# Softplus stage of the selective-scan step: the exponential kept in the F2 PSUM bank, its correction term moved between engines, and the B/C projection rescheduled

A Trainium2 kernel in raw Bass, reviewed for correctness before it was run.

## The reference

~~~python
import numpy as np
import jax
import jax.numpy as jnp
def _softmax(x, axis=-1):
    return jax.nn.softmax(x, axis=axis)
def _gelu(x):
    return jax.nn.gelu(x, approximate=True)
def _silu(x):
    return jax.nn.silu(x)
def _sigmoid(x):
    return jax.nn.sigmoid(x)
def _layernorm(x, axis=-1, eps=1e-05):
    m = jnp.mean(x, axis=axis, keepdims=True)
    v = jnp.var(x, axis=axis, keepdims=True)
    return (x - m) / jnp.sqrt(v + eps)
def _scatter_add(tgt, idx, src, axis=0):
    return tgt.at[idx].add(src)
def _segment_sum(src, seg, n):
    return jax.ops.segment_sum(src, seg, n)
kernel_name = 'mk_conv_preact_d2_conv_nchw512_r4_bf2af3'
def setup_inputs(seed: int=0):
    np.random.seed(seed)
    _w = jnp.asarray
    def _rec_inputs():
        import jax
        import jax.numpy as jnp
        _gk = jax.random.key(seed)
        x = -0.0003929 + 0.9999 * jax.random.normal(jax.random.fold_in(_gk, 1), (8, 128, 16, 16), jnp.float32)
        return x
    x = _rec_inputs()
    def _L0_conv_setup():
        import jax, jax.numpy as jnp
        import numpy as np
        DIM = 128
        HEADS = 8
        HEAD_DIM = DIM // HEADS
        SCALE = HEAD_DIM ** (-0.5)
        B, H, W = (8, 16, 16)
        def rotate_every_two(x):
            x1 = x[..., ::2]
            x2 = x[..., 1::2]
            return jnp.stack([-x2, x1], axis=-1).reshape(x.shape)
        def theta_shift(x, sin, cos):
            return x * cos + rotate_every_two(x) * sin
        key = jax.random.key(seed)
        ks = jax.random.split(key, 6)
        N = H * W
        x = jax.random.normal(ks[0], (B, DIM, H, W), jnp.float32)
        sin = jax.random.uniform(ks[1], (N, HEAD_DIM), jnp.float32, minval=-1.0, maxval=1.0)
        cos = jax.random.uniform(ks[2], (N, HEAD_DIM), jnp.float32, minval=-1.0, maxval=1.0)
        w_qkvo = jax.random.normal(ks[3], (4 * DIM, DIM), jnp.float32) * DIM ** (-0.5)
        b_qkvo = jnp.zeros((4 * DIM,), jnp.float32)
        w_lepe = jax.random.normal(ks[4], (DIM, 1, 5, 5), jnp.float32) * 0.1
        b_lepe = jnp.zeros((DIM,), jnp.float32)
        w_proj = jax.random.normal(ks[5], (DIM, DIM), jnp.float32) * DIM ** (-0.5)
        b_proj = jnp.zeros((DIM,), jnp.float32)
        return dict(x=x, sin=sin, cos=cos, w_qkvo=w_qkvo, b_qkvo=b_qkvo, w_lepe=w_lepe, b_lepe=b_lepe, w_proj=w_proj, b_proj=b_proj)
    _L0_conv_all = _L0_conv_setup()
    _L0_conv_in = {k: v for k, v in _L0_conv_all.items() if k in ('sin', 'cos', 'w_qkvo', 'b_qkvo', 'w_lepe', 'b_lepe', 'w_proj', 'b_proj')}
    del _L0_conv_all
    def _L1_conv_setup():
        import jax, jax.numpy as jnp
        import numpy as np
        INPUT_DIM = 128
        OUTPUT_DIM = 128
        D_STATE = 16
        D_CONV = 4
        EXPAND = 2
        D_MODEL = INPUT_DIM // 4
        D_INNER = EXPAND * D_MODEL
        DT_RANK = (D_MODEL + 15) // 16
        def layernorm(x, w, b, eps=1e-05):
            mu = jnp.mean(x, axis=-1, keepdims=True)
            var = jnp.var(x, axis=-1, keepdims=True)
            return (x - mu) * jax.lax.rsqrt(var + eps) * w + b
        def selective_scan(u, delta, A, Bm, Cm, Dp):
            N, L, d = u.shape
            s = A.shape[1]
            def step(h, inp):
                u_t, d_t, B_t, C_t = inp
                h = jnp.exp(d_t[:, :, None] * A) * h + (d_t * u_t)[:, :, None] * B_t[:, None, :]
                y = jnp.einsum('nds,ns->nd', h, C_t)
                return (h, y)
            h0 = jnp.zeros((N, d, s), u.dtype)
            xs = (u.transpose(1, 0, 2), delta.transpose(1, 0, 2), Bm.transpose(1, 0, 2), Cm.transpose(1, 0, 2))
            _, ys = jax.lax.scan(step, h0, xs)
            return ys.transpose(1, 0, 2) + u * Dp
        def mamba(xc, W_in, conv_w, conv_b, W_x, W_dt, b_dt, A_log, Dp, W_out):
            d_inner = W_in.shape[0] // 2
            d_conv = conv_w.shape[-1]
            d_state = A_log.shape[1]
            dt_rank = W_dt.shape[1]
            xz = xc @ W_in.T
            xp, z = jnp.split(xz, 2, axis=-1)
            xt = xp.transpose(0, 2, 1)
            xt = jax.lax.conv_general_dilated(xt, conv_w, window_strides=(1,), padding=[(d_conv - 1, 0)], dimension_numbers=('NCH', 'OIH', 'NCH'), feature_group_count=d_inner)
            xt = jax.nn.silu(xt + conv_b[None, :, None])
            xs = xt.transpose(0, 2, 1)
            dbl = xs @ W_x.T
            dt = dbl[..., :dt_rank]
            Bm = dbl[..., dt_rank:dt_rank + d_state]
            Cm = dbl[..., dt_rank + d_state:]
            delta = jax.nn.softplus(dt @ W_dt.T + b_dt)
            A = -jnp.exp(A_log)
            y = selective_scan(xs, delta, A, Bm, Cm, Dp)
            y = y * jax.nn.silu(z)
            return y @ W_out.T
        key = jax.random.key(seed)
        ks = jax.random.split(key, 10)
        r = lambda k, s, sc=0.02: jax.random.normal(k, s, dtype=jnp.float32) * sc
        return {'x': jax.random.normal(ks[0], (8, INPUT_DIM, 16, 16), dtype=jnp.float32), 'norm_w': jnp.ones((INPUT_DIM,), jnp.float32), 'norm_b': jnp.zeros((INPUT_DIM,), jnp.float32), 'W_in': r(ks[1], (2 * D_INNER, D_MODEL)), 'conv_w': r(ks[2], (D_INNER, 1, D_CONV), 0.1), 'conv_b': jnp.zeros((D_INNER,), jnp.float32), 'W_x': r(ks[3], (DT_RANK + 2 * D_STATE, D_INNER)), 'W_dt': r(ks[4], (D_INNER, DT_RANK), 0.1), 'b_dt': r(ks[5], (D_INNER,), 0.5), 'A_log': jnp.log(jnp.broadcast_to(jnp.arange(1, D_STATE + 1, dtype=jnp.float32), (D_INNER, D_STATE))), 'D': jnp.ones((D_INNER,), jnp.float32), 'W_out': r(ks[6], (D_MODEL, D_INNER)), 'proj_w': r(ks[7], (OUTPUT_DIM, INPUT_DIM)), 'proj_b': jnp.zeros((OUTPUT_DIM,), jnp.float32), 'skip_scale': jnp.ones((1,), jnp.float32)}
    _L1_conv_all = _L1_conv_setup()
    _L1_conv_in = {k: v for k, v in _L1_conv_all.items() if k in ('norm_w', 'norm_b', 'W_in', 'conv_w', 'conv_b', 'W_x', 'W_dt', 'b_dt', 'A_log', 'D', 'W_out', 'proj_w', 'proj_b', 'skip_scale')}
    del _L1_conv_all
    return {'x': x, 'L0_conv_sin': _L0_conv_in['sin'], 'L0_conv_cos': _L0_conv_in['cos'], 'L0_conv_w_qkvo': _L0_conv_in['w_qkvo'], 'L0_conv_b_qkvo': _L0_conv_in['b_qkvo'], 'L0_conv_w_lepe': _L0_conv_in['w_lepe'], 'L0_conv_b_lepe': _L0_conv_in['b_lepe'], 'L0_conv_w_proj': _L0_conv_in['w_proj'], 'L0_conv_b_proj': _L0_conv_in['b_proj'], 'L1_conv_norm_w': _L1_conv_in['norm_w'], 'L1_conv_norm_b': _L1_conv_in['norm_b'], 'L1_conv_W_in': _L1_conv_in['W_in'], 'L1_conv_conv_w': _L1_conv_in['conv_w'], 'L1_conv_conv_b': _L1_conv_in['conv_b'], 'L1_conv_W_x': _L1_conv_in['W_x'], 'L1_conv_W_dt': _L1_conv_in['W_dt'], 'L1_conv_b_dt': _L1_conv_in['b_dt'], 'L1_conv_A_log': _L1_conv_in['A_log'], 'L1_conv_D': _L1_conv_in['D'], 'L1_conv_W_out': _L1_conv_in['W_out'], 'L1_conv_proj_w': _L1_conv_in['proj_w'], 'L1_conv_proj_b': _L1_conv_in['proj_b'], 'L1_conv_skip_scale': _L1_conv_in['skip_scale']}
def reference(x, L0_conv_sin, L0_conv_cos, L0_conv_w_qkvo, L0_conv_b_qkvo, L0_conv_w_lepe, L0_conv_b_lepe, L0_conv_w_proj, L0_conv_b_proj, L1_conv_norm_w, L1_conv_norm_b, L1_conv_W_in, L1_conv_conv_w, L1_conv_conv_b, L1_conv_W_x, L1_conv_W_dt, L1_conv_b_dt, L1_conv_A_log, L1_conv_D, L1_conv_W_out, L1_conv_proj_w, L1_conv_proj_b, L1_conv_skip_scale):
    import jax
    import jax.numpy as jnp
    def _L0_conv_ref(x, sin, cos, w_qkvo, b_qkvo, w_lepe, b_lepe, w_proj, b_proj):
        import jax, jax.numpy as jnp
        import numpy as np
        DIM = 128
        HEADS = 8
        HEAD_DIM = DIM // HEADS
        SCALE = HEAD_DIM ** (-0.5)
        B, H, W = (8, 16, 16)
        def rotate_every_two(x):
            x1 = x[..., ::2]
            x2 = x[..., 1::2]
            return jnp.stack([-x2, x1], axis=-1).reshape(x.shape)
        def theta_shift(x, sin, cos):
            return x * cos + rotate_every_two(x) * sin
        Bx, C, Hx, Wx = x.shape
        N = Hx * Wx
        qkvo = jnp.einsum('bchw,oc->bohw', x, w_qkvo) + b_qkvo[None, :, None, None]
        qkv = qkvo[:, :3 * DIM]
        o = qkvo[:, 3 * DIM:]
        v_sp = qkv[:, 2 * DIM:3 * DIM]
        lepe = jax.lax.conv_general_dilated(v_sp, w_lepe, window_strides=(1, 1), padding=((2, 2), (2, 2)), dimension_numbers=('NCHW', 'OIHW', 'NCHW'), feature_group_count=DIM) + b_lepe[None, :, None, None]
        qkv5 = qkv.reshape(Bx, 3, HEADS, HEAD_DIM, N).transpose(1, 0, 2, 4, 3)
        q, k, v = (qkv5[0], qkv5[1], qkv5[2])
        q = jax.nn.elu(q) + 1.0
        k = jax.nn.elu(k) + 1.0
        q_mean = q.mean(axis=-2, keepdims=True)
        eff = SCALE * jnp.einsum('bnod,bntd->bnot', q_mean, k)
        eff = jax.nn.softmax(eff, axis=-1).swapaxes(-1, -2)
        k = k * eff * N
        q_rope = theta_shift(q, sin, cos)
        k_rope = theta_shift(k, sin, cos)
        z = 1.0 / (jnp.einsum('bntd,bnod->bnto', q, k.mean(axis=-2, keepdims=True)) + 1e-06)
        inv_sqrt_n = N ** (-0.5)
        kv = jnp.einsum('bntd,bnte->bnde', k_rope * inv_sqrt_n, v * inv_sqrt_n)
        res = jnp.einsum('bntd,bnde->bnte', q_rope, kv) * z
        res = res.transpose(0, 1, 3, 2).reshape(Bx, DIM, Hx, Wx)
        res = res + lepe
        out = jnp.einsum('bchw,oc->bohw', res * o, w_proj) + b_proj[None, :, None, None]
        return out
    def _L1_conv_ref(x, norm_w, norm_b, W_in, conv_w, conv_b, W_x, W_dt, b_dt, A_log, D, W_out, proj_w, proj_b, skip_scale):
        import jax, jax.numpy as jnp
        import numpy as np
        INPUT_DIM = 128
        OUTPUT_DIM = 128
        D_STATE = 16
        D_CONV = 4
        EXPAND = 2
        D_MODEL = INPUT_DIM // 4
        D_INNER = EXPAND * D_MODEL
        DT_RANK = (D_MODEL + 15) // 16
        def layernorm(x, w, b, eps=1e-05):
            mu = jnp.mean(x, axis=-1, keepdims=True)
            var = jnp.var(x, axis=-1, keepdims=True)
            return (x - mu) * jax.lax.rsqrt(var + eps) * w + b
        def selective_scan(u, delta, A, Bm, Cm, Dp):
            N, L, d = u.shape
            s = A.shape[1]
            def step(h, inp):
                u_t, d_t, B_t, C_t = inp
                h = jnp.exp(d_t[:, :, None] * A) * h + (d_t * u_t)[:, :, None] * B_t[:, None, :]
                y = jnp.einsum('nds,ns->nd', h, C_t)
                return (h, y)
            h0 = jnp.zeros((N, d, s), u.dtype)
            xs = (u.transpose(1, 0, 2), delta.transpose(1, 0, 2), Bm.transpose(1, 0, 2), Cm.transpose(1, 0, 2))
            _, ys = jax.lax.scan(step, h0, xs)
            return ys.transpose(1, 0, 2) + u * Dp
        def mamba(xc, W_in, conv_w, conv_b, W_x, W_dt, b_dt, A_log, Dp, W_out):
            d_inner = W_in.shape[0] // 2
            d_conv = conv_w.shape[-1]
            d_state = A_log.shape[1]
            dt_rank = W_dt.shape[1]
            xz = xc @ W_in.T
            xp, z = jnp.split(xz, 2, axis=-1)
            xt = xp.transpose(0, 2, 1)
            xt = jax.lax.conv_general_dilated(xt, conv_w, window_strides=(1,), padding=[(d_conv - 1, 0)], dimension_numbers=('NCH', 'OIH', 'NCH'), feature_group_count=d_inner)
            xt = jax.nn.silu(xt + conv_b[None, :, None])
            xs = xt.transpose(0, 2, 1)
            dbl = xs @ W_x.T
            dt = dbl[..., :dt_rank]
            Bm = dbl[..., dt_rank:dt_rank + d_state]
            Cm = dbl[..., dt_rank + d_state:]
            delta = jax.nn.softplus(dt @ W_dt.T + b_dt)
            A = -jnp.exp(A_log)
            y = selective_scan(xs, delta, A, Bm, Cm, Dp)
            y = y * jax.nn.silu(z)
            return y @ W_out.T
        B, C, H, W = x.shape
        L = H * W
        xf = x.reshape(B, C, L).transpose(0, 2, 1)
        xn = layernorm(xf, norm_w, norm_b)
        c4 = C // 4
        ch = jnp.stack(jnp.split(xn, 4, axis=2), axis=0)
        ch = ch.reshape(4 * B, L, c4)
        y = mamba(ch, W_in, conv_w, conv_b, W_x, W_dt, b_dt, A_log, D, W_out)
        y = y + skip_scale * ch
        y = y.reshape(4, B, L, c4).transpose(1, 2, 0, 3).reshape(B, L, C)
        y = layernorm(y, norm_w, norm_b)
        y = y @ proj_w.T + proj_b
        out = y.transpose(0, 2, 1).reshape(B, proj_w.shape[0], H, W)
        return out
    def _gn(v, G=32, eps=1e-05):
        B_, C_, H_, W_ = v.shape
        g = v.reshape(B_, G, C_ // G, H_, W_)
        m = jnp.mean(g, axis=(2, 3, 4), keepdims=True)
        s = jnp.var(g, axis=(2, 3, 4), keepdims=True)
        return ((g - m) / jnp.sqrt(s + eps)).reshape(v.shape)
    def _ln_c(v, eps=1e-06):
        m = jnp.mean(v, axis=1, keepdims=True)
        s = jnp.var(v, axis=1, keepdims=True)
        return (v - m) / jnp.sqrt(s + eps)
    def _ln_t(v, eps=1e-05):
        m = jnp.mean(v, axis=-1, keepdims=True)
        s = jnp.var(v, axis=-1, keepdims=True)
        return (v - m) / jnp.sqrt(s + eps)
    def _to_tokens(v):
        B_, C_, H_, W_ = v.shape
        return v.reshape(B_, C_, H_ * W_).transpose(0, 2, 1)
    def _from_tokens(t, like):
        B_, C_, H_, W_ = like.shape
        return t.transpose(0, 2, 1).reshape(B_, C_, H_, W_)
    x = x + _L0_conv_ref(_gn(x), L0_conv_sin, L0_conv_cos, L0_conv_w_qkvo, L0_conv_b_qkvo, L0_conv_w_lepe, L0_conv_b_lepe, L0_conv_w_proj, L0_conv_b_proj)
    x = x + _L1_conv_ref(_gn(x), L1_conv_norm_w, L1_conv_norm_b, L1_conv_W_in, L1_conv_conv_w, L1_conv_conv_b, L1_conv_W_x, L1_conv_W_dt, L1_conv_b_dt, L1_conv_A_log, L1_conv_D, L1_conv_W_out, L1_conv_proj_w, L1_conv_proj_b, L1_conv_skip_scale)
    return x
_drawn_inputs = setup_inputs
def setup_inputs(seed=0):
    import zlib
    import numpy as np
    out = dict(_drawn_inputs(seed))
    spreads = {'L0_conv_b_qkvo': (0.0, 0.1),
     'L0_conv_b_lepe': (0.0, 0.1),
     'L0_conv_b_proj': (0.0, 0.1),
     'L1_conv_norm_w': (1.0, 0.2),
     'L1_conv_norm_b': (0.0, 0.1),
     'L1_conv_conv_b': (0.0, 0.8),
     'L1_conv_D': (1.0, 0.6),
     'L1_conv_proj_b': (0.0, 0.1)}
    factors = {'L1_conv_W_in': 8.0,
     'L1_conv_conv_w': 8.0,
     'L1_conv_W_x': 8.0,
     'L1_conv_W_dt': 8.0,
     'L1_conv_b_dt': 8.0,
     'L1_conv_A_log': 8.0,
     'L1_conv_W_out': 8.0}
    for name, (base, spread) in spreads.items():
        noise = np.random.default_rng([zlib.crc32(name.encode()), seed]).standard_normal(out[name].shape)
        drawn = base * np.exp(spread * noise) if base else spread * noise
        out[name] = jnp.asarray(drawn.astype(out[name].dtype))
    for name, factor in factors.items():
        out[name] = (out[name] * factor).astype(out[name].dtype)
    return out
~~~

## The kernel before

This version passed the check below.

Parts that the change does not touch are left out, as marked.

~~~python
from contextlib import ExitStack
import concourse.bass as bass
from concourse import mybir
F32 = mybir.dt.float32
BF16 = mybir.dt.bfloat16
ALU = mybir.AluOpType
ACT = mybir.ActivationFunctionType
AX_X = mybir.AxisListType.X
P = 128
B, C, H, W = 8, 128, 16, 16
T = H * W
HEADS, HD = 8, 16
Q, CM = 4, 32
DI, DS, DCONV, DTR = 64, 16, 4, 2
GROUPS, DD = 8, 8
KS, PAD = 5, 2
WP = W + 2 * PAD
PATCH = ((0, 0), (0, 1), (0, 3), (1, 3))
PLACES = ((0, 0), (0, 1), (1, -1), (1, 1), (2, 0), (3, -1), (3, 1), (4, 0))
ROUNDS = len(PLACES)
SHIFTS = [y * WP + x for y, x in PATCH]
GN_EPS = LN_EPS = 1e-5
LOADS = 4
# ... lines 24 to 34 left out
CC, CC_COLS = columns([("group", P), ("eps", 1), ("ident", P), ("head", P), ("headq", P), ("rot", P), ("groupsum", P),
                       ("center", P), ("mean", P), ("half", P), ("zeps", 1), ("pick", 4 * P), ("place", P),
                       ("ident32", CM)])
def block_kernel(nc, x, w0, w1, cc, out):
    with ExitStack() as ctx:
        def sb(name, shape, dt=F32):
            return ctx.enter_context(nc.sbuf_tensor(name, shape, dt))
        sems = {}
        def S(name):
            if name not in sems:
                sems[name] = ctx.enter_context(nc.semaphore(name))
            return sems[name]
        X = sb("X", [P, B, T])
        W0s, W1s, CCs = sb("W0s", [P, W0_COLS]), sb("W1s", [P, W1_COLS]), sb("CCs", [P, CC_COLS])
        gst, gmv, gin = sb("gst", [P, B, 6]), sb("gmv", [P, B, 2]), sb("gin", [P, B, 2])
        gavg, gnv, gln, grs, gsq = (sb(n, [P, B, w]) for n, w in
                                    (("gavg", 2), ("gnv", 1), ("gln", 1), ("grs", 1), ("gsq", 1)))
        wpatch = sb("wpatch", [P, Q * ROUNDS, CM])
        wtap = sb("wtap", [P, DI])
        wdt = sb("wdt", [P, P])
        negA0, negA = sb("negA0", [P, GROUPS]), sb("negA", [P, GROUPS])
        bout = sb("bout", [P, 1])
        cwout = sb("cwout", [P, 2, P])
        dsel = sb("dsel", [P, 4, CM])
        xg0, e_qk, r_qk = sb("xg0", [P, T]), sb("e_qk", [P, 2, T]), sb("r_qk", [P, 2, T])
        QK, kraw = sb("QK", [P, 2, T]), sb("kraw", [P, T])
        qsum, Mq, nmx, Ex, sumE, rE, ksum, Mk = (sb(n, [P, w]) for n, w in (
            ("qsum", 1), ("Mq", P), ("nmx", 1), ("Ex", T), ("sumE", 1), ("rE", 1), ("ksum", 1), ("Mk", P)))
        vS, oS = sb("vS", [P, T]), [sb(f"oS_{j}", [P, T]) for j in range(2)]
        vpad = sb("vpad", [P, WP * WP + SHIFTS[-1]])
        V4 = sb("V4", [P, Q, WP * WP])
        t1, t2 = sb("t1", [P, 2, T]), sb("t2", [P, 2, T])
        QKR = [sb(f"QKR_{j}", [P, 2, T]) for j in range(2)]
        lz, zS = sb("lz", [P, T]), [sb(f"zS_{j}", [P, T]) for j in range(2)]
        KVT, KVM = sb("KVT", [P, 4, P]), [sb(f"KVM_{j}", [P, P]) for j in range(2)]
        u1, u2, u3 = sb("u1", [P, T]), sb("u2", [P, T]), sb("u3", [P, T])
        x1sq, gi, ga, nv, lnv, rs = (sb(n, [P, w]) for n, w in (
            ("x1sq", T), ("gi", 2), ("ga", 2), ("nv", 1), ("lnv", 1), ("rs", 1)))
        xg, sq, lr, rr, xl = (sb(n, [P, T]) for n in ("xg", "sq", "lr", "rr", "xl"))
        XN = [sb(f"XN_{j}", [P, DCONV - 1 + T]) for j in range(2)]
        XN4 = sb("XN4", [P, Q, T])
        xk = [sb(f"xk_{j}", [P, T]) for j in range(2)]
        xs = [sb(f"xs_{j}", [P, 2, T]) for j in range(2)]
        zs = [sb(f"zs_{j}", [P, 2, T]) for j in range(2)]
        ab, rl, em, lnu, um1, cor, dl1 = (sb(n, [P, 2 * T]) for n in ("ab", "rl", "em", "lnu", "um1", "cor", "dl1"))
        delta = sb("delta", [P, 2 * T])
        du = [sb(f"du_{j}", [P, 2 * T]) for j in range(2)]
        dlt = [sb(f"dlt_{k}", [P, 4, T]) for k in range(LOADS)]
        bc = sb("bc", [2 * 2 * DS, 2 * T])
        Bs = [sb(f"Bs_{j}", [P, 2, 2 * T]) for j in range(2)]
        Cs = [sb(f"Cs_{j}", [P, 2, 2 * T]) for j in range(2)]
        dec = [sb(f"dec_{j}", [P, 4, T]) for j in range(4)]
        hst = [sb(f"hst_{j}", [P, 4 * T]) for j in range(4)]
        y2 = sb("y2", [P, 2, T])
        sq2, lr2, rr2, xl2 = (sb(n, [P, T]) for n in ("sq2", "lr2", "rr2", "xl2"))
        F0, F1, F2, Y = (ctx.enter_context(nc.psum_tensor(n, [P, 512], F32)) for n in ("F0", "F1", "F2", "Y"))
        DU = ctx.enter_context(nc.psum_tensor("DU", [P, 2, 2, 2 * T], F32))
        def flat(ap):
            return ap.rearrange("p a t -> p (a t)")
        def wt(name, i=0, n=None, rows=P):
            for tile, table in ((W0s, W0), (W1s, W1), (CCs, CC)):
                if name in table:
                    a, w = table[name]
                    n = w if n is None else n
                    return tile[0:rows, a + i:a + i + n]
        def wait(eng, name, count):
            if not isinstance(count, int) or count > 0:
                eng.wait_ge(S(name), count)
        def begin(chain, b, j, at=0):
            steps = chain(b, j)
            return [steps, at + next(steps, IDLE), at]
        def segment(works, s):
            for work in works:
                while work[1] == s:
                    work[1] = work[2] + next(work[0], IDLE)
        def periods(eng, chains, start, unit, finish):
            weights, front, mid, tail, back = chains
            def run(works, last):
                for s in range(last):
                    segment(works, s)
            def period(b, j, ahead=3, behind=True):
# ... lines 116 to 139 left out
        SIDES = 4
        SEGMENTS = SIDES * GROUPS
        IDLE = 100 * SEGMENTS
        PROLOGUE = ((18, 48, 88), (48, 88), (90,), (29,))
        LAG = 1
        LEAD = 2
        v_dram = nc.dram_tensor("v_scratch", [P, WP * WP + SHIFTS[-1]], F32).ap()
        xn_dram = nc.dram_tensor("xn_scratch", [P, DCONV - 1 + T], F32).ap()
        delta_dram = nc.dram_tensor("delta_scratch", [2, DI, 2, 2 * T], F32).ap()
        bc_dram = nc.dram_tensor("bc_scratch", [2, DS, 2 * 2 * T], F32).ap()
        x_dram = x.rearrange("b c h w -> c b (h w)")
        out_dram = out.rearrange("b c h w -> c b (h w)")
        block = ctx.enter_context(nc.Block())
        @block.sync
        def _(sp):
            sp.dma_start(X[:, 0:1, :], x_dram[:, 0:1, :]).then_inc(S("x0_loaded"), 16)
            cc_first = CC["ident"][0]
            sp.dma_start(CCs[:, 0:cc_first], cc[:, 0:cc_first]).then_inc(S("group_loaded"), 16)
            cc_split = CC["pick"][0]
            sp.dma_start(CCs[:, cc_first:cc_split], cc[:, cc_first:cc_split]).then_inc(S("cc_loaded"), 16)
            sp.dma_start(X[:, 1:, :], x_dram[:, 1:, :]).then_inc(S("x_loaded"), 16)
            sp.dma_start(CCs[:, cc_split:], cc[:, cc_split:]).then_inc(S("w1_loaded"), 16)
            sp.dma_start(W1s[:], w1).then_inc(S("w1_loaded"), 16)
            def front(b, j):
                yield 11
                sp.wait_ge(S("vpad_ready"), b + 1)
                sp.dma_start(v_dram, vpad[:]).then_inc(S("v_out"), 16)
                yield 20
                sp.wait_ge(S("v_out"), 16 * (b + 1))
                for n, off in enumerate(SHIFTS):
                    sp.dma_start(V4[CM * n:CM * n + CM, :, :],
                                 v_dram[:, off:off + WP * WP].rearrange("(q c) n -> c q n", q=Q)).then_inc(
                                     S("v_shifted"), 16)
            def mid(b, j):
                yield 24
                sp.wait_ge(S("xn_ready"), b + 1)
                sp.dma_start(xn_dram, XN[j][:]).then_inc(S("xn_out"), 16)
                yield 24
                sp.wait_ge(S("xn_out"), 16 * (b + 1))
                for k in range(DCONV):
                    sp.dma_start(XN4[CM * k:CM * k + CM, :, :],
                                 xn_dram[:, k:k + T].rearrange("(q c) t -> c q t", q=Q)).then_inc(S("xn_shifted"), 16)
            def tail(b, j):
                yield 7
                sp.wait_ge(S("bc_ready"), b + 1)
                sp.dma_start(bc_dram.rearrange("w s (h n) -> h (w s) n", h=2), bc[:]).then_inc(S("bc_out"), 16)
                yield 11
                sp.wait_ge(S("bc_out"), 16 * (b + 1))
                for which, copies in enumerate((Bs[j], Cs[j])):
                    sp.dma_start(flat(copies[:]), bc_dram[which].unsqueeze(1).broadcast_to(
                        [DS, DD, 2 * 2 * T])).then_inc(S("bc_copied"), 16)
                yield 14
                sp.wait_ge(S("delta_ready"), b + 1)
                wait(sp, "decay_ready", GROUPS * (b - 1))
                for half in range(2):
                    sp.dma_start(delta_dram[j, :, half, :], delta[DI * half:DI * half + DI, :]).then_inc(
                        S("delta_out"), 16)
            def back(b, j):
                yield 31
                sp.wait_ge(S("f2_read"), b + 2)
                sp.dma_start(out_dram[:, bass.ds(b, 1), :], X[:, bass.ds(b, 1), :]).then_inc(S("stored"), 16)
            def load_delta(b, j, g):
                if g == 0:
                    sp.wait_ge(S("delta_out"), 16 * 2 * (b + 1))
                wait(sp, "decay_ready", GROUPS * b + g - LOADS + 1)
                rows = delta_dram[j, DD * g:DD * g + DD].rearrange("d h n -> d (h n)")
                sp.dma_start(flat(dlt[g % LOADS][:]), rows.unsqueeze(0).broadcast_to([DS, DD, 4 * T])).then_inc(
                    S(f"delta_copied_{g % LOADS}"), 16)
            def start():
                for g in range(LOADS):
                    load_delta(0, 0, g)
            def unit(b, j, g, side, more):
                side()
                side()
                if g + LOADS < GROUPS:
                    load_delta(b, j, g + LOADS)
                elif more:
                    load_delta(b + 1, 1 - j, g + LOADS - GROUPS)
                side()
                side()
# ... lines 220 to 224 left out
        def _(pe):
# ... lines 226 to 235 left out
            def weights(b, j):
                yield 3
                averages(1, 1, B, F2)
                yield 9
                pe.wait_ge(S("gavg_ready"), 2)
                pe.wait_ge(S("w0_loaded"), 16)
                pe.wait_ge(S("w1_loaded"), 32)
                mm(F2[:, 0:P], wt("wdt_in", rows=DTR), wt("wdt_out", rows=DTR), start=True, stop=True)
                mm(F2[:, P:P + 1], wt("pw"), wt("lnb"), start=True, stop=True)
                for kg in range(2):
                    last = mm(F2[:, T + P * kg:T + P * kg + P], wt("wout", P * kg, P), wt("center"),
                              start=True, stop=True)
                last.then_inc(S("wprod_done"), 1)
# ... lines 249 to 300 left out
                pe.wait_ge(S("kvm_ready"), b + 1)
                pe.wait_ge(S("rope_ready"), b + 1)
                mm(F1[:, T:2 * T], KVM[j][:], QKR[j][:, 0, :], start=True, stop=True).then_inc(S("res_done"), 1)
                yield 12
                pe.wait_ge(S("u3_ready"), b + 1)
                mm(F1[:, 0:T], wt("wproj"), u3[:], start=True, stop=True).then_inc(S("proj_done"), 1)
                yield 15
                pe.wait_ge(S("gi_ready"), b + 1)
                mm(F1[:, T:T + 2], wt("groupsum"), gi[:], start=True, stop=True).then_inc(S("g2_done"), 1)
                yield 19
                pe.wait_ge(S("xg_ready"), b + 1)
                mm(F1[:, 0:T], wt("center"), xg[:], start=True, stop=True).then_inc(S("xc_done"), 1)
                yield 20
                pe.wait_ge(S("sq_ready"), b + 1)
                mm(F1[:, T:2 * T], wt("mean"), sq[:], start=True, stop=True).then_inc(S("var_done"), 1)
            def quarters(half):
                return XN4[:].rearrange("p (a h) t -> p a h t", h=2)[:, :, half, :]
            def tail(b, j):
                yield 4
                pe.wait_ge(S("xn_shifted"), 16 * DCONV * (b + 1))
                wait(pe, "bc_ready", b)
                wait(pe, "f2_read", max(1, b - 1) if isinstance(b, int) else b - 1)
                for half in range(2):
                    last = mm(F2[DI * half:DI * half + DI, :], wtap[:], quarters(half), start=True, stop=True)
                last.then_inc(S("xp_done"), 1)
                yield 5
                pe.wait_ge(S("xs_ready"), b + 1)
                for kg in range(2):
                    for i in range(Q):
                        half, qq = divmod(i, 2)
                        last = mm(F2[CM * i:CM * i + CM, T * kg:T * kg + T], wt("wz", CM * kg, CM),
                                  XN4[:, 2 * qq + half, :], start=True, stop=True)
                last.then_inc(S("z_done"), 1)
                yield 6
                pe.wait_ge(S("zs_ready"), b + 1)
                mm(F2[:], wdt[:], flat(xs[j][:]), start=True, stop=True).then_inc(S("dt_done"), 1)
                yield 7
                pe.wait_ge(S("abs_ready"), b + 1)
                mm(F2[0:2 * 2 * DS, :], wt("wBC"), flat(xs[j][:]), start=True, stop=True).then_inc(S("bc_done"), 1)
            def back(b, j):
                yield 16
                pe.wait_ge(S("y2_ready"), b + 1)
                pe.wait_ge(S("xk_ready"), b + 1)
                pe.wait_ge(S("f2_read"), b + 1)
                pe.wait_ge(S("bc_ready"), min(b + 3, B) if isinstance(b, int) else b + 3)
                for kg in range(2):
                    mm(F2[:, 0:T], cwout[:, kg, :], y2[:, kg, :], start=(kg == 0), stop=False)
                mm(F2[:, 0:T], wt("center"), xk[j][:], start=False, stop=True).then_inc(S("xc2_done"), 1)
                yield 24
                pe.wait_ge(S("sq2_ready"), b + 1)
                mm(F2[:, T:2 * T], wt("mean"), sq2[:], start=True, stop=True).then_inc(S("var2_done"), 1)
                yield 28
                pe.wait_ge(S("xl2_ready"), b + 1)
                mm(F2[:, 0:T], wt("pw"), xl2[:], start=True, stop=True).then_inc(S("proj2_done"), 1)
            def broadcast_du(u, j, g):
                wait(pe, "h_ready", u - 1)
                kg, s4 = divmod(g, 4)
                for half in range(2):
                    p0 = DI * half + CM * kg
                    last = mm(DU[:, g % 2, half, :], wt("pick", P * s4, P)[p0:p0 + CM], du[j][p0:p0 + CM, :],
                              start=True, stop=True)
                last.then_inc(S("du_bc"), 1)
            def collect(b, j, g):
                pe.wait_ge(S("hc_ready"), GROUPS * b + g + 1)
                if g == 0:
                    wait(pe, "y2_ready", b)
                kg = g // 4
                if g % 4 == 0:
                    for i in range(Q):
                        half, qq = divmod(i, 2)
                        mm(Y[CM * i:CM * i + CM, T * kg:T * kg + T], dsel[:, 2 * half + kg, :], xs[j][:, qq, :],
                           start=True, stop=False)
                for i in range(Q):
                    last = mm(Y[CM * i:CM * i + CM, T * kg:T * kg + T], wt("place", CM * (g % 4), CM),
# ... lines 375 to 400 left out
        def _(act):
# ... lines 402 to 413 left out
            def deviations(k, lo, hi):
                act.wait_ge(S("gnv_ready"), k + 1)
                af(gln[:, lo:hi, :], gnv[:, lo:hi, :], ACT.Ln, bias=wt("eps"), scale=-1.0).then_inc(S("gln_ready"), 1)
                act.wait_ge(S("gln_ready"), k + 1)
                af(grs[:, lo:hi, :], gln[:, lo:hi, :], ACT.Exp, scale=-0.5).then_inc(S("grs_ready"), 1)
            def front(b, j):
                yield 2
                act.wait_ge(S("qk_done"), b + 1)
                for i in range(2):
                    bias, src = wt("bqkvo", i, 1), F0[:, T * i:T * i + T]
                    af(e_qk[:, i, :], src, ACT.Exp, bias=bias)
                    af(r_qk[:, i, :], src, ACT.Relu, bias=bias).then_inc(S("qk_act"), 1)
                yield 8
                act.wait_ge(S("q_ready"), b + 1)
                af(Mq[:], wt("headq"), ACT.Copy, scale=qsum[:]).then_inc(S("mq_ready"), 1)
                yield 10
                act.wait_ge(S("vo_done"), b + 1)
                wait(act, "lepe_done", b)
                af(vpad[:, 0:WP * WP].rearrange("p (h w) -> p h w", h=WP)[:, PAD:PAD + H, PAD:PAD + W],
                   F0[:, 0:T].rearrange("p (h w) -> p h w", h=H),
                   ACT.Identity, bias=wt("bqkvo", 2, 1)).then_inc(S("vpad_ready"), 1)
                yield 10
                af(vS[:], F0[:, 0:T], ACT.Identity, bias=wt("bqkvo", 2, 1))
                yield 10
                wait(act, "u3_ready", b - 1)
                af(oS[j][:], F0[:, T:2 * T], ACT.Identity, bias=wt("bqkvo", 3, 1)).then_inc(S("o_ready"), 1)
                yield 14
                act.wait_ge(S("nmx_ready"), b + 1)
                af(Ex[:], F0[:, 0:T], ACT.Exp, bias=nmx[:], accum_out=sumE[:]).then_inc(S("exp_eff"), 1)
                yield 17
                act.wait_ge(S("kk_ready"), b + 1)
                af(Mk[:], wt("head"), ACT.Copy, scale=ksum[:]).then_inc(S("mk_ready"), 1)
                yield 20
                act.wait_ge(S("den_done"), b + 1)
                wait(act, "u1_ready", b - 1)
                af(lz[:], F0[:, 0:T], ACT.Ln, bias=wt("zeps")).then_inc(S("lz_ready"), 1)
                yield 28
                act.wait_ge(S("lz_ready"), b + 1)
                af(zS[j][:], lz[:], ACT.Exp, scale=-1.0).then_inc(S("zS_ready"), 1)
                yield 28
                act.wait_ge(S("kvT_done"), b + 1)
                nc.scalar.copy(flat(KVT[:]), F0[:]).then_inc(S("kvT_ready"), 1)
            def mid(b, j):
# ... lines 457 to 460 left out
                yield 16
                act.wait_ge(S("nv_ready"), b + 1)
                af(lnv[:], nv[:], ACT.Ln, bias=wt("eps"), scale=-1.0).then_inc(S("lnv_ready"), 1)
                yield 16
                act.wait_ge(S("lnv_ready"), b + 1)
                af(rs[:], lnv[:], ACT.Exp, scale=-0.5).then_inc(S("rs_ready"), 1)
                yield 18
                act.wait_ge(S("xc_done"), b + 1)
                af(sq[:], F1[:, 0:T], ACT.Square).then_inc(S("sq_ready"), 1)
                yield 20
                act.wait_ge(S("var_done"), b + 1)
                af(lr[:], F1[:, T:2 * T], ACT.Ln, bias=wt("eps")).then_inc(S("lr_ready"), 1)
                yield 20
                act.wait_ge(S("lr_ready"), b + 1)
                af(rr[:], lr[:], ACT.Exp, scale=-0.5).then_inc(S("rr_ready"), 1)
                yield 23
                act.wait_ge(S("xl_ready"), b + 1)
                wait(act, "z_done", b)
                wait(act, "xk_ready", b - 1)
                af(XN[j][:, DCONV - 1:], xl[:], ACT.Identity, bias=wt("lnb")).then_inc(S("xn_ready"), 1)
            def tail(b, j):
                yield 4
                act.wait_ge(S("xp_done"), b + 1)
                wait(act, "y_summed", GROUPS * (b - 1))
                af(flat(xs[j][:]), F2[:], ACT.Silu, bias=wt("convb")).then_inc(S("xs_ready"), 1)
                act.wait_ge(S("z_done"), b + 1)
                wait(act, "y2_ready", b - 1)
                af(flat(zs[j][:]), F2[:], ACT.Silu).then_inc(S("zs_ready"), 1)
                nc.scalar.preload_act_table_set("natural_log_exp_and_others")
                yield 4
                act.wait_ge(S("dt_done"), b + 1)
                wait(act, "delta_ready", b)
                af(rl[:], F2[:], ACT.Relu, bias=wt("bdt"))
                af(ab[:], F2[:], ACT.Abs, bias=wt("bdt")).then_inc(S("abs_ready"), 1)
                yield 4
                act.wait_ge(S("abs_ready"), b + 1)
                wait(act, "cor_ready", b)
                af(em[:], ab[:], ACT.Exp, scale=-1.0).then_inc(S("em_ready"), 1)
                yield 5
                act.wait_ge(S("em_ready"), b + 1)
                wait(act, "dl1_ready", b)
                af(lnu[:], em[:], ACT.Ln, bias=1.0).then_inc(S("lnu_ready"), 1)
                yield 6
                act.wait_ge(S("bc_done"), b + 1)
                wait(act, "bc_copied", 16 * 2 * b)
                wait(act, "hc_ready", GROUPS * (b - 1))
                nc.scalar.copy(bc[:], F2[0:2 * 2 * DS, :]).then_inc(S("bc_ready"), 1)
                yield 16
                wait(act, "xc2_done", b - 1)
                af(xk[j][:], XN[j][:, DCONV - 1:], ACT.Copy, scale=wt("skip")).then_inc(S("xk_ready"), 1)
            def back(b, j):
                yield 23
                act.wait_ge(S("xc2_done"), b + 1)
                af(sq2[:], F2[:, 0:T], ACT.Square).then_inc(S("sq2_ready"), 1)
                yield 25
                act.wait_ge(S("var2_done"), b + 1)
                af(lr2[:], F2[:, T:2 * T], ACT.Ln, bias=wt("eps")).then_inc(S("lr2_ready"), 1)
                yield 25
                act.wait_ge(S("lr2_ready"), b + 1)
                af(rr2[:], lr2[:], ACT.Exp, scale=-0.5).then_inc(S("rr2_ready"), 1)
            def decay(b, g):
                wait(act, "h_ready", GROUPS * b + g - 3)
                act.wait_ge(S(f"delta_copied_{g % LOADS}"), 16 * (GROUPS // LOADS * b + g // LOADS + 1))
                af(dec[g % 4][:, :, 1:T], dlt[g % LOADS][:, :, 1:T], ACT.Exp, scale=negA[:, g:g + 1]).then_inc(
                    S("decay_ready"), 1)
            def start():
                act.wait_ge(S("negA_ready"), 1)
                for g in range(LEAD):
                    decay(0, g)
            def unit(b, j, g, side, more):
                side()
                side()
                if g + LEAD < GROUPS:
                    decay(b, g + LEAD)
                elif more:
                    decay(b + 1, g + LEAD - GROUPS)
                side()
                side()
            def weights(b, j):
                yield 10
                deviations(1, 1, B)
                yield 23
                act.wait_ge(S("w0_loaded"), 16)
                act.wait_ge(S("w1_loaded"), 32)
                af(negA0[:], wt("alog"), ACT.Exp).then_inc(S("expA"), 1)
            setup()
            periods(act, (weights, front, mid, tail, back), start, unit, lambda: None)
        @block.gpsimd
        def _(pool):
            tt = nc.gpsimd.tensor_tensor
            nc.gpsimd.memset(vpad[:], 0.0).then_inc(S("vpad_zero"), 1)
            for j in range(2):
                nc.gpsimd.memset(XN[j][:, 0:DCONV - 1], 0.0).then_inc(S("borders_zero"), 1)
            for tile in dec:
                nc.gpsimd.memset(tile[:, :, 0:1], 0.0).then_inc(S("borders_zero"), 1)
            pool.wait_ge(S("w0_loaded"), 16)
            def front(b, j):
                yield 20
                pool.wait_ge(S("kk_ready"), b + 1)
                tt(t1[:], QK[:], wt("cos").unsqueeze(1).broadcast_to([P, 2, T]), ALU.mult).then_inc(S("t1_ready"), 1)
                yield 22
                pool.wait_ge(S("t1_ready"), b + 1)
                pool.wait_ge(S("t2_ready"), b + 1)
                wait(pool, "res_done", b - 1)
                tt(QKR[j][:], t1[:], t2[:], ALU.add).then_inc(S("rope_ready"), 1)
            def mid(b, j):
                yield 10
                pool.wait_ge(S("u2_ready"), b + 1)
                pool.wait_ge(S("o_ready"), b + 1)
                tt(u3[:], u2[:], oS[j][:], ALU.mult).then_inc(S("u3_ready"), 1)
            def tail(b, j):
                yield 8
                pool.wait_ge(S("um1_ready"), b + 1)
                tt(cor[:], um1[:], em[:], ALU.subtract).then_inc(S("cor_ready"), 1)
                pool.wait_ge(S("cor_ready"), b + 1)
                pool.wait_ge(S("lnu_ready"), b + 1)
                tt(dl1[:], lnu[:], cor[:], ALU.subtract).then_inc(S("dl1_ready"), 1)
                yield 12
                pool.wait_ge(S("dl1_ready"), b + 1)
                wait(pool, "delta_out", 16 * 2 * b)
                tt(delta[:], dl1[:], rl[:], ALU.add).then_inc(S("delta_ready"), 1)
                pool.wait_ge(S("delta_ready"), b + 1)
                wait(pool, "du_bc", GROUPS * (b - 1))
                tt(du[j][:], delta[:], flat(xs[j][:]), ALU.mult).then_inc(S("du_ready"), 1)
            def back(b, j):
                yield from ()
            def unit(b, j, g, side, more):
                side()
                side()
                u = GROUPS * b + g
                pool.wait_ge(S("h_ready"), u + 1)
                if g == 0:
                    pool.wait_ge(S("bc_copied"), 16 * 2 * (b + 1))
                tt(hst[g % 4][:], hst[g % 4][:], flat(Cs[j][:]), ALU.mult).then_inc(S("hc_ready"), 1)
                side()
                side()
            def weights(b, j):
                yield from ()
            periods(pool, (weights, front, mid, tail, back), lambda: None, unit, lambda: None)
        @block.vector
        def _(dve):
            v = nc.vector
            def setup():
                statistics(0, 0, 1, F0)
                dve.wait_ge(S("cc_loaded"), 16)
                dve.wait_ge(S("borders_zero"), 6)
            def statistics(k, lo, hi, bank):
                for b in range(lo, hi):
                    dve.wait_ge(S(("x0_loaded", "x_loaded")[k]), 16)
                    v.bn_stats(gst[:, b, :], X[:, b, :]).then_inc(S("gst_ready"), 1)
# ... lines 611 to 617 left out
                dve.wait_ge(S("gsq_ready"), 2 * k + 1)
                v.tensor_tensor(gin[:, lo:hi, 1:2], gsq[:, lo:hi, :], gmv[:, lo:hi, 1:2], ALU.add).then_inc(
                    S("gin_ready"), 1)
                dve.wait_ge(S("gavg_done"), k + 1)
# ... lines 622 to 626 left out
                dve.wait_ge(S("gsq_ready"), 2 * k + 2)
                v.tensor_tensor(gnv[:, lo:hi, :], gsq[:, lo:hi, :], gavg[:, lo:hi, 1:2], ALU.subtract).then_inc(
                    S("gnv_ready"), 1)
            def weights(b, j):
                yield 0
                statistics(1, 1, B, F2)
                yield 8
                dve.wait_ge(S("w0_loaded"), 16)
# ... lines 635 to 642 left out
                dve.wait_ge(S("wprod_done"), 1)
                v.tensor_tensor(wdt[:], F2[:, 0:P], wt("half"), ALU.mult)
                v.tensor_copy(flat(cwout[:]), F2[:, T:2 * T])
                v.tensor_tensor(bout[:], F2[:, P:P + 1], wt("pb"), ALU.add).then_inc(S("f2_read"), 1)
                yield 24
                dve.wait_ge(S("expA"), 1)
                v.tensor_scalar(negA[:], negA0[:], -1.0, None, ALU.mult).then_inc(S("negA_ready"), 1)
            def front(b, j):
# ... lines 651 to 653 left out
                v.tensor_scalar(xg0[:].unsqueeze(1), X[:, bass.ds(b, 1), :], gavg[:, bass.ds(b, 1), 0:1],
                                grs[:, bass.ds(b, 1), :], ALU.subtract, ALU.mult).then_inc(S("xg0_ready"), 1)
                yield 5
                dve.wait_ge(S("qk_act"), 2 * b + 2)
                v.scalar_tensor_tensor(out=QK[:, 0, :], in0=e_qk[:, 0, :], scalar=1.0, in1=r_qk[:, 0, :],
                                       op0=ALU.min, op1=ALU.add, accum_out=qsum[:]).then_inc(S("q_ready"), 1)
                yield 5
                v.scalar_tensor_tensor(out=kraw[:], in0=e_qk[:, 1, :], scalar=1.0, in1=r_qk[:, 1, :],
                                       op0=ALU.min, op1=ALU.add).then_inc(S("k_ready"), 1)
                yield 14
                dve.wait_ge(S("eff_done"), b + 1)
# ... lines 665 to 678 left out
                yield 31
                dve.wait_ge(S("kv_done"), b + 1)
                wait(dve, "res_done", b - 1)
                v.tensor_tensor(KVM[j][:], F0[:, 0:P], wt("head"), ALU.mult).then_inc(S("kvm_ready"), 1)
            def mid(b, j):
                yield 10
                dve.wait_ge(S("res_done"), b + 1)
                dve.wait_ge(S("zS_ready"), b + 1)
                v.tensor_tensor(u1[:], F1[:, T:2 * T], zS[j][:], ALU.mult).then_inc(S("u1_ready"), 1)
                yield 11
                dve.wait_ge(S("lepe_done"), b + 1)
                dve.wait_ge(S("u1_ready"), b + 1)
                v.scalar_tensor_tensor(out=u2[:], in0=F1[:, 0:T], scalar=wt("blepe"), in1=u1[:],
                                       op0=ALU.add, op1=ALU.add).then_inc(S("u2_ready"), 1)
                yield 14
                dve.wait_ge(S("proj_done"), b + 1)
                xb = X[:, bass.ds(b, 1), :]
                v.scalar_tensor_tensor(out=xb, in0=F1[:, 0:T].unsqueeze(1), scalar=wt("bproj"), in1=xb,
                                       op0=ALU.add, op1=ALU.add, accum_out=gi[:, 0:1]).then_inc(S("x1_ready"), 1)
                yield 17
                dve.wait_ge(S("g2_done"), b + 1)
                v.tensor_copy(ga[:], F1[:, T:T + 2]).then_inc(S("ga_ready"), 1)
                yield 17
                dve.wait_ge(S("ga_ready"), b + 1)
                v.scalar_tensor_tensor(out=nv[:], in0=ga[:, 0:1], scalar=ga[:, 0:1], in1=ga[:, 1:2],
                                       op0=ALU.mult, op1=ALU.subtract).then_inc(S("nv_ready"), 1)
                yield 19
                dve.wait_ge(S("rs_ready"), b + 1)
                wait(dve, "xc_done", b)
                v.tensor_scalar(xg[:].unsqueeze(1), X[:, bass.ds(b, 1), :], ga[:, 0:1], rs[:], ALU.subtract,
                                ALU.mult).then_inc(S("xg_ready"), 1)
                yield 22
                dve.wait_ge(S("rr_ready"), b + 1)
                v.scalar_tensor_tensor(out=xl[:], in0=F1[:, 0:T], scalar=wt("lnw"), in1=rr[:],
                                       op0=ALU.mult, op1=ALU.mult).then_inc(S("xl_ready"), 1)
            def tail(b, j):
                yield 5
                dve.wait_ge(S("em_ready"), b + 1)
                wait(dve, "cor_ready", b)
                v.tensor_scalar(um1[:], em[:], 1.0, -1.0, ALU.add, ALU.add).then_inc(S("um1_ready"), 1)
            def back(b, j):
                yield 4
                dve.wait_ge(S("y_summed"), GROUPS * (b + 1))
                v.tensor_tensor(flat(y2[:]), Y[:], flat(zs[j][:]), ALU.mult).then_inc(S("y2_ready"), 1)
                yield 27
                dve.wait_ge(S("rr2_ready"), b + 1)
                v.scalar_tensor_tensor(out=xl2[:], in0=F2[:, 0:T], scalar=wt("lnw"), in1=rr2[:],
                                       op0=ALU.mult, op1=ALU.mult).then_inc(S("xl2_ready"), 1)
                yield 31
                dve.wait_ge(S("proj2_done"), b + 1)
                xb = X[:, bass.ds(b, 1), :]
                v.scalar_tensor_tensor(out=xb, in0=F2[:, 0:T].unsqueeze(1), scalar=bout[:], in1=xb,
                                       op0=ALU.add, op1=ALU.add).then_inc(S("f2_read"), 1)
            def unit(b, j, g, side, more):
                u = GROUPS * b + g
                steps = flat(DU[:, g % 2])
                dve.wait_ge(S("du_bc"), u + 1)
                if g == 0:
                    dve.wait_ge(S("bc_copied"), 16 * 2 * (b + 1))
                v.tensor_tensor(steps, steps, flat(Bs[j][:]), ALU.mult).then_inc(S("b_ready"), 1)
                side()
                side()
                dve.wait_ge(S("b_ready"), u + 1)
                dve.wait_ge(S("decay_ready"), u + 1)
                wait(dve, "y_summed", u - 3)
                v.tensor_tensor_scan(hst[g % 4][:], flat(dec[g % 4][:]), steps, 0.0,
                                     ALU.mult, ALU.add).then_inc(S("h_ready"), 1)
                side()
                side()
            setup()
            periods(dve, (weights, front, mid, tail, back), lambda: None, unit, lambda: None)
def kernel(**inputs):
    import numpy as np
    import concourse.bacc as bacc
    from concourse.bass_utils import run_bass_kernel_spmd as run
    a = {k: np.asarray(v) for k, v in inputs.items()}
# ... lines 755 to 765 left out
    for n, (py, px) in enumerate(PLACES):
        for k, (y, x) in enumerate(PATCH):
            tap = (py + y, px + x)
            if tap not in placed and 0 <= min(tap) and max(tap) < KS:
                placed.add(tap)
                wlepe[k, :, :, n] = a["L0_conv_w_lepe"][:, 0, tap[0], tap[1]].reshape(Q, CM).T
    wlepe = wlepe.reshape(P, Q * ROUNDS)
    w0 = pack(W0, W0_COLS, {
# ... lines 774 to 776 left out
        "cos": np.tile(a["L0_conv_cos"].T, (HEADS, 1)), "sin": np.tile(a["L0_conv_sin"].T, (HEADS, 1))})
# ... lines 778 to 790 left out
    w1 = pack(W1, W1_COLS, {
        "lnw": col(a["L1_conv_norm_w"]), "lnb": col(a["L1_conv_norm_b"]), "wxp": np.tile(W_in[:DI].T, (DCONV, 1)),
# ... lines 793 to 821 left out
    for name, v in (("x", a["x"]), ("w0", w0), ("w1", w1), ("cc", cc)):
        arrays[name] = np.ascontiguousarray(v)
        args.append(nc.dram_tensor(name, v.shape, mybir.dt.from_np(v.dtype), kind="ExternalInput").ap())
    out = nc.dram_tensor("out", (B, C, H, W), F32, kind="ExternalOutput").ap()
# ... lines 826 to 829 left out
~~~

## The change

The softplus that produces `delta` needs exp(-|x|), a log of one plus it, and a rounding correction. The change drops the SBUF tile `em` and writes the exponential back over the `F2` bank. ScalarE forms `um1 = 1 + em` and `lnu` from that bank, and one VectorE instruction builds `cor`, so GpSimd loses one of its elementwise passes. The B/C matmul, which reuses `F2`, moves to a later segment and waits until the bank has been read.

~~~diff
--- before.py
+++ after.py
@@ -75,9 +75,9 @@
         XN4 = sb("XN4", [P, Q, T])
         xk = [sb(f"xk_{j}", [P, T]) for j in range(2)]
         xs = [sb(f"xs_{j}", [P, 2, T]) for j in range(2)]
         zs = [sb(f"zs_{j}", [P, 2, T]) for j in range(2)]
-        ab, rl, em, lnu, um1, cor, dl1 = (sb(n, [P, 2 * T]) for n in ("ab", "rl", "em", "lnu", "um1", "cor", "dl1"))
+        ab, rl, lnu, um1, cor, dl1 = (sb(n, [P, 2 * T]) for n in ("ab", "rl", "lnu", "um1", "cor", "dl1"))
         delta = sb("delta", [P, 2 * T])
         du = [sb(f"du_{j}", [P, 2 * T]) for j in range(2)]
         dlt = [sb(f"dlt_{k}", [P, 4, T]) for k in range(LOADS)]
         bc = sb("bc", [2 * 2 * DS, 2 * T])
@@ -179,9 +179,9 @@
                 for k in range(DCONV):
                     sp.dma_start(XN4[CM * k:CM * k + CM, :, :],
                                  xn_dram[:, k:k + T].rearrange("(q c) t -> c q t", q=Q)).then_inc(S("xn_shifted"), 16)
             def tail(b, j):
-                yield 7
+                yield 9
                 sp.wait_ge(S("bc_ready"), b + 1)
                 sp.dma_start(bc_dram.rearrange("w s (h n) -> h (w s) n", h=2), bc[:]).then_inc(S("bc_out"), 16)
                 yield 11
                 sp.wait_ge(S("bc_out"), 16 * (b + 1))
@@ -333,10 +333,11 @@
                 last.then_inc(S("z_done"), 1)
                 yield 6
                 pe.wait_ge(S("zs_ready"), b + 1)
                 mm(F2[:], wdt[:], flat(xs[j][:]), start=True, stop=True).then_inc(S("dt_done"), 1)
-                yield 7
-                pe.wait_ge(S("abs_ready"), b + 1)
+                yield 8
+                pe.wait_ge(S("lnu_ready"), b + 1)
+                pe.wait_ge(S("cor_ready"), b + 1)
                 mm(F2[0:2 * 2 * DS, :], wt("wBC"), flat(xs[j][:]), start=True, stop=True).then_inc(S("bc_done"), 1)
             def back(b, j):
                 yield 16
                 pe.wait_ge(S("y2_ready"), b + 1)
@@ -493,15 +494,17 @@
                 af(rl[:], F2[:], ACT.Relu, bias=wt("bdt"))
                 af(ab[:], F2[:], ACT.Abs, bias=wt("bdt")).then_inc(S("abs_ready"), 1)
                 yield 4
                 act.wait_ge(S("abs_ready"), b + 1)
-                wait(act, "cor_ready", b)
-                af(em[:], ab[:], ACT.Exp, scale=-1.0).then_inc(S("em_ready"), 1)
+                af(F2[:], ab[:], ACT.Exp, scale=-1.0).then_inc(S("em_ready"), 1)
                 yield 5
                 act.wait_ge(S("em_ready"), b + 1)
+                wait(act, "cor_ready", b)
+                af(um1[:], F2[:], ACT.Identity, bias=1.0)
+                yield 5
                 wait(act, "dl1_ready", b)
-                af(lnu[:], em[:], ACT.Ln, bias=1.0).then_inc(S("lnu_ready"), 1)
-                yield 6
+                af(lnu[:], F2[:], ACT.Ln, bias=1.0).then_inc(S("lnu_ready"), 1)
+                yield 8
                 act.wait_ge(S("bc_done"), b + 1)
                 wait(act, "bc_copied", 16 * 2 * b)
                 wait(act, "hc_ready", GROUPS * (b - 1))
                 nc.scalar.copy(bc[:], F2[0:2 * 2 * DS, :]).then_inc(S("bc_ready"), 1)
@@ -569,10 +572,8 @@
                 pool.wait_ge(S("o_ready"), b + 1)
                 tt(u3[:], u2[:], oS[j][:], ALU.mult).then_inc(S("u3_ready"), 1)
             def tail(b, j):
                 yield 8
-                pool.wait_ge(S("um1_ready"), b + 1)
-                tt(cor[:], um1[:], em[:], ALU.subtract).then_inc(S("cor_ready"), 1)
                 pool.wait_ge(S("cor_ready"), b + 1)
                 pool.wait_ge(S("lnu_ready"), b + 1)
                 tt(dl1[:], lnu[:], cor[:], ALU.subtract).then_inc(S("dl1_ready"), 1)
                 yield 12
@@ -711,12 +712,13 @@
                 dve.wait_ge(S("rr_ready"), b + 1)
                 v.scalar_tensor_tensor(out=xl[:], in0=F1[:, 0:T], scalar=wt("lnw"), in1=rr[:],
                                        op0=ALU.mult, op1=ALU.mult).then_inc(S("xl_ready"), 1)
             def tail(b, j):
-                yield 5
-                dve.wait_ge(S("em_ready"), b + 1)
-                wait(dve, "cor_ready", b)
-                v.tensor_scalar(um1[:], em[:], 1.0, -1.0, ALU.add, ALU.add).then_inc(S("um1_ready"), 1)
+                yield 6
+                dve.wait_ge(S("lnu_ready"), b + 1)
+                wait(dve, "dl1_ready", b)
+                v.scalar_tensor_tensor(out=cor[:], in0=um1[:], scalar=1.0, in1=F2[:],
+                                       op0=ALU.subtract, op1=ALU.subtract).then_inc(S("cor_ready"), 1)
             def back(b, j):
                 yield 4
                 dve.wait_ge(S("y_summed"), GROUPS * (b + 1))
                 v.tensor_tensor(flat(y2[:]), Y[:], flat(zs[j][:]), ALU.mult).then_inc(S("y2_ready"), 1)
~~~

## The check

The check is the build for the chip, then a run in the instruction-level simulator with its race detector on. The run must end, and the outputs must be finite and agree with the reference within bounds. The ways it can end:

A. it passes
B. a data race: two accesses to the same memory (SBUF, PSUM or DRAM) that nothing orders, a PSUM bank conflict among them
C. a semaphore race: a wait that different increments can meet, or an increment or clear that is not ordered with a wait and can change what the wait sees
D. deadlock or hang: instructions wait on each other for ever, whether the build finds the cycle, the simulator stops, or the run times out
E. NaN or inf turns up in an output or on the way
F. wrong values: finite, but they differ from the reference by more than the check allows
G. a read of memory that was never written or still holds another tile's data, or an access out of bounds
H. the build refuses the kernel: no space, an operand or instruction that the hardware rules do not allow, or a check of the builder such as low-precision accumulation
I. the chip stops the program with an error

## The review, before the run

**F2 within one trip.** This bank is the main risk, because it now holds `em` as well as matmul results.
- PE writes the dt product and increments `dt_done`. ScalarE waits on it, reads the bank for `rl` and `ab`, and waits `abs_ready` before `af(F2[:], ab[:], ACT.Exp, scale=-1.0)`. The overwrite therefore follows both reads.
- ScalarE waits `em_ready` at b+1 before its `um1` and `lnu` reads.
- VectorE waits `lnu_ready` at b+1. `lnu` is the last of the three ScalarE instructions, so the bank is quiet when `cor` reads it.
- PE waits both `lnu_ready` and `cor_ready` at b+1 before the B/C matmul.
- ScalarE next touches F2 after `bc_done`. No two engines overlap on the bank, so the collision rule of the Trainium skill's page "PSUM — Partial Sum Buffer" is kept.

**F2 across chains.** `back` starts on F2 after `bc_ready` at `min(b + 3, B)`, which now also follows the `cor` read. The next tail's xp matmul waits `bc_ready` at b and `f2_read`. Every group begins with `start=True`, so ScalarE's write leaves no accumulation state that matters.

**um1 has no increment of its own.** VectorE sees it through `lnu_ready`, which a later ScalarE instruction increments. The accepted version already relies on this pattern: `e_qk` is ordered by the `qk_act` increment on `r_qk`.

**Reuse on the next trip.**
- `um1` is rewritten after `wait(act, "cor_ready", b)`, its only reader's increment.
- `lnu` is rewritten after `dl1_ready` at b.
- `cor` is rewritten after VectorE's new `wait(dve, "dl1_ready", b)`.
- `rl` keeps `delta_ready`, and `ab` is written and read on ScalarE alone.

**Counts.** `em_ready`, `lnu_ready`, `cor_ready` and `dl1_ready` each rise by one per tail, from one instruction. `cor_ready` moves from GpSimd to VectorE with no second producer. `um1_ready` loses its increment and its only shown wait together.

**Progress.** The yields stay in nondecreasing order, as `segment` needs: ScalarE 4,4,4,5,5,8,16; PE 4,5,6,8; sync 9,11,14; VectorE 6; GpSimd 8,12.
- VectorE at segment 6 needs ScalarE segment 5, which needs PE segment 6.
- Segment 6 lies in unit 1, after VectorE has issued scan 1. The old wait at segment 5 came before that scan and already needed PE segment 6.
- PE at segment 8 needs VectorE segment 6, and ScalarE at 8 needs PE 8.
- ScalarE has issued decays up to group 2 before segment 4 and group 3 before segment 6. The decays of scans 1 and 2 therefore do not wait on the blocked ScalarE step.
- Sync at 9 waits for ScalarE 8 and then loads delta for group 6, whose decay is issued in unit 4.
- In the prologue, tail 0 starts at 90, so VectorE sits at 96 and PE at 98. Both come before the existing ScalarE step at 106, so the prologue still reaches them.

A conflict would need a left-out PE step at segment 8 or earlier that depends on a later ScalarE step. The efficiency matmul is the candidate, but its `F0` destination is not free until ScalarE's segment 10 reads.

**Operand rules.** `cor` takes `um1` from SBUF and `F2` from PSUM, so there is only one PSUM tensor input. The ScalarE write is fp32, which PSUM accepts. All shapes are [128, 512]. `bias=1.0` was already used with Ln, and Identity already runs in this kernel.

**Numerics.** Old: `((em + 1) - 1) - em`. New: `um1` is stored as fp32 `em + 1`, then `(um1 - 1) - em` with the same operand order. `dl1 = lnu - cor` is unchanged. All of F2 is written before it is read.

The place that deserves least trust is the segment order around 6 to 8, where VectorE, ScalarE and PE now wait on each other in a longer chain and part of PE's program is not shown.

Chances: A 0.89, B 0.03, C 0.01, D 0.03, E 0.005, F 0.015, G 0.005, H 0.01, I 0.005.

Forecast: A

## The result

The version passed the check.

## An earlier try

An earlier version of this change failed with a data race:

~~~text
PsumBankConflict: PSUM bank conflict (core 0): DVE READ(F2) and the earlier Activation READ(F2) both use PSUM bank 2, partitions 0-31, and nothing orders them: the earlier instruction is Activation instruction #51 and engine DVE is only synchronized with Activation instructions through #50. Two engines may not access one 2048-byte PSUM bank within the same 32-partition quadrant at the same time, reads included and whether or not their bytes overlap (here partitions 0-127 on Activation and 0-127 on DVE): the bank is one single-ported RAM per partition and the hardware does not arbitrate. On trn2 the NEFF runs to completion and NRT reports TRAINIUM_NC_ERROR_TYPE_PSUM_COLLISION (NRT_EXEC_COMPLETED_WITH_ERR, code 1004), a colliding read can return corrupted data and a colliding Activation or DVE write is mostly dropped; measured for every pairing of a PE write, an Activation read or write and a DVE read or write in one block, clean across quadrants and across banks. Order the two with a semaphore wait, or put them on different banks. (neuron-cc's scheduler fences such pairs, in a pass concourse does not run; Tile serializes the accesses to each PSUM bank.)
[cut]
~~~

From that version to this one:

~~~diff
--- before.py
+++ after.py
@@ -493,19 +493,19 @@
                 wait(act, "delta_ready", b)
                 af(rl[:], F2[:], ACT.Relu, bias=wt("bdt"))
                 af(ab[:], F2[:], ACT.Abs, bias=wt("bdt")).then_inc(S("abs_ready"), 1)
                 yield 4
                 act.wait_ge(S("abs_ready"), b + 1)
                 af(F2[:], ab[:], ACT.Exp, scale=-1.0).then_inc(S("em_ready"), 1)
                 yield 5
                 act.wait_ge(S("em_ready"), b + 1)
                 wait(act, "cor_ready", b)
-                af(um1[:], F2[:], ACT.Identity, bias=1.0).then_inc(S("um1_ready"), 1)
+                af(um1[:], F2[:], ACT.Identity, bias=1.0)
                 yield 5
                 wait(act, "dl1_ready", b)
                 af(lnu[:], F2[:], ACT.Ln, bias=1.0).then_inc(S("lnu_ready"), 1)
                 yield 8
                 act.wait_ge(S("bc_done"), b + 1)
                 wait(act, "bc_copied", 16 * 2 * b)
                 wait(act, "hc_ready", GROUPS * (b - 1))
                 nc.scalar.copy(bc[:], F2[0:2 * 2 * DS, :]).then_inc(S("bc_ready"), 1)
                 yield 16
@@ -708,19 +708,19 @@
                 wait(dve, "xc_done", b)
                 v.tensor_scalar(xg[:].unsqueeze(1), X[:, bass.ds(b, 1), :], ga[:, 0:1], rs[:], ALU.subtract,
                                 ALU.mult).then_inc(S("xg_ready"), 1)
                 yield 22
                 dve.wait_ge(S("rr_ready"), b + 1)
                 v.scalar_tensor_tensor(out=xl[:], in0=F1[:, 0:T], scalar=wt("lnw"), in1=rr[:],
                                        op0=ALU.mult, op1=ALU.mult).then_inc(S("xl_ready"), 1)
             def tail(b, j):
                 yield 6
-                dve.wait_ge(S("um1_ready"), b + 1)
+                dve.wait_ge(S("lnu_ready"), b + 1)
                 wait(dve, "dl1_ready", b)
                 v.scalar_tensor_tensor(out=cor[:], in0=um1[:], scalar=1.0, in1=F2[:],
                                        op0=ALU.subtract, op1=ALU.subtract).then_inc(S("cor_ready"), 1)
             def back(b, j):
                 yield 4
                 dve.wait_ge(S("y_summed"), GROUPS * (b + 1))
                 v.tensor_tensor(flat(y2[:]), Y[:], flat(zs[j][:]), ALU.mult).then_inc(S("y2_ready"), 1)
                 yield 27
                 dve.wait_ge(S("rr2_ready"), b + 1)
~~~

## Which parts matter

Each of these was run through the same check:

- the change without its part at lines 337 to 338 (from `yield 7`) of the kernel before: failed with a data race ("PsumBankConflict: PSUM bank conflict (core 0): PE WRITE(F2) and the earlier Activation WRITE(F2) both use PSUM bank 2, partitions 0-31, and nothing orders them: the earlier instruction is Activation instruction #49 and engine PE is only synchronized with Activation instructions through #48. Two engines may not access one 2048-byte PSUM bank within the same 32-partition quadrant at the same time, reads included and whether or not their bytes overlap (here partitions 0-127 on Activation and 0-63 on PE): the bank is one single-ported RAM per partition and t")

## Why

The risk is that `em` now lives in `F2`, a PSUM bank that PE, ScalarE and VectorE all use within one tail. Three hand-overs keep it sound, and runs decide two of them.

**ScalarE to VectorE.** ScalarE performs three accesses in order: `af(F2[:], ab[:], ACT.Exp, scale=-1.0)`, then `af(um1[:], F2[:], ACT.Identity, bias=1.0)`, then the `lnu` read. VectorE then reads `F2` as `in1` of the `cor` instruction. Its `dve.wait_ge(S("lnu_ready"), b + 1)` names the last of the three, so ScalarE has left the bank.

The earlier try waited on `um1_ready` instead. Everything `cor` consumes, `um1` and `em`, was already written by then, so no data dependence was missing. The detector still reported "DVE READ(F2) and the earlier Activation READ(F2)", with VectorE synchronized one ScalarE instruction short. By code order, that unsynchronized read is the `lnu` one. Two reads of one bank conflict, as the Trainium skill's page "PSUM — Partial Sum Buffer" states. Between that try and this version, only VectorE's wait and the `um1_ready` increment it had waited on changed.

The wait on `lnu_ready` also covers `um1`, which precedes it on ScalarE and has no increment of its own.

**VectorE and ScalarE to PE.** The B/C matmul overwrites part of `F2`. Before the change, `abs_ready` was enough, because ScalarE's last read of the dt result was `ab`. Now a ScalarE write and three reads follow.

With that hunk left out, the run failed with "PE WRITE(F2) and the earlier Activation WRITE(F2)": PE was synchronized only up to the instruction before the new `Exp` write. The new waits on `lnu_ready` and `cor_ready` at `b + 1` close this.

By the code, `cor_ready` alone implies `lnu_ready`, since VectorE waits on the latter before it increments the former. Dropping either wait was not run.

**The next trip.**
- The `Exp` write needs no extra wait for the last `cor` read. PE must pass `cor_ready` at `b + 1` before the B/C matmul. The next dt matmul comes later on PE, and ScalarE waits for its `dt_done`.
- `um1` is rewritten only after `wait(act, "cor_ready", b)`. By the code that line is redundant: ScalarE's copy to `bc` on the previous trip already waited for `bc_done`, and PE increments that only after it has passed the same `cor_ready` count. Dropping the line was not run.
- `cor` is rewritten only after `wait(dve, "dl1_ready", b)`, the increment of its reader on GpSimd.

**Progress.** The B/C matmul now depends on VectorE, so the copy to `bc` moves to segment 8 and the sync engine's `bc_ready` wait to segment 9. The run ended, so this order has no cycle. Keeping the old segment numbers with the new waits was not run, so the evidence does not show whether the later yields are needed for progress or only for speed.

**Numerics.** The old form was `em + 1`, add -1, then subtract `em`. The new one stores `em + 1` in fp32 and computes `(um1 - 1) - em`. The outputs stayed within bounds. VectorE takes only one PSUM tensor, which the operand rules allow. The matmuls that reuse the bank begin with `start=True`, so ScalarE's data is not accumulated into.

## On a chip

The pass leaves open the timing and the exact bits of ScalarE's `Exp` and `Ln`, which the Trainium skill's page "ScalarE: Activation LUTs" describes as table approximations; no run above shows that the simulator matches them. For the bank itself, the page on PSUM says that a collision of two engines' reads is raised on hardware too, and the waits in the code are what prevents it.

## The review in hindsight

The forecast was right. The deciding step was "`lnu` is the last of the three ScalarE instructions, so the bank is quiet when `cor` reads it": it asked when ScalarE leaves the bank, not merely when `cor`'s inputs exist. That is exactly the difference between this version and the earlier try that failed.

The review also credited PE's two waits before the B/C matmul, and the run without that part confirms that the hunk is needed. It did not say that `lnu_ready` there already follows from `cor_ready`, which is harmless.

It placed its least trust in the segment order around 6 to 8. The runs shown put the sharp edge on the bank hand-overs instead, though the review had worked through those first and closed them.

## What to carry to other kernels

When an intermediate moves from SBUF into a PSUM bank that several engines use, order engines by the last access to the bank, not by when the needed data is ready. Two reads from different engines conflict as well, as the earlier try shows and the Trainium skill's page "PSUM — Partial Sum Buffer" states. Then find every later access to that bank by another engine: a wait that covered the old last reader, like `abs_ready` here, no longer covers the new accesses.
